# A change to a kernel

A Trainium2 kernel in Tile for eight cores. Each change is traced through the code before it is run; then its result is given, and at the end why.

## The inputs

From the reference program:

~~~python
kernel_name = 'mk_seq_postln_d1_jaxref_r8_56b916'
_drawn_inputs = setup_float32
def setup_float32(seed: int=0):
    np.random.seed(seed)
    _w = jnp.asarray
    def _L0_attn_setup():
        import jax, jax.numpy as jnp
        import numpy as np
        D_MODEL = 256
        N_QUERY = 4
        N_HEAD = 8
        D_HEAD = D_MODEL // (N_QUERY * N_HEAD)
        D_KV = D_HEAD * N_HEAD
        BATCH, SEQ = (2, 256)
        key = jax.random.key(0)
        ks = jax.random.split(key, 5)
        w_scale = 1.0 / np.sqrt(D_MODEL).astype(np.float32)
        x = jax.random.normal(ks[0], (BATCH, SEQ, D_MODEL), jnp.float32)
        Wq = jax.random.normal(ks[1], (D_MODEL, D_MODEL), jnp.float32) * w_scale
        Wk = jax.random.normal(ks[2], (D_KV, D_MODEL), jnp.float32) * w_scale
        Wv = jax.random.normal(ks[3], (D_KV, D_MODEL), jnp.float32) * w_scale
        memory = jax.random.normal(ks[4], (D_KV, D_KV), jnp.float32) * 0.02
        memory_norm = jnp.ones((D_KV, 1), jnp.float32)
        memory_weight = jnp.ones((1,), jnp.float32)
        return dict(x=x, Wq=Wq, Wk=Wk, Wv=Wv, memory=memory, memory_norm=memory_norm, memory_weight=memory_weight)
    _L0_attn_in = _L0_attn_setup()
    def _L0_ffn_setup():
        import jax, jax.numpy as jnp
        import numpy as np
        D_MODEL = 256
        D_EXPERT = 1024
        EPS = 1e-08
        def ternary_quant(w):
            scale = jnp.mean(jnp.abs(w)) + EPS
            q = jnp.clip(jnp.round(w / scale), -1.0, 1.0) * scale
            return w + jax.lax.stop_gradient(q - w)
        key = jax.random.key(0)
        k_x, k_up, k_gate, k_down = jax.random.split(key, 4)
        std_in = 1.0 / np.sqrt(D_MODEL)
        std_exp = 1.0 / np.sqrt(D_EXPERT)
        return {'x': jax.random.normal(k_x, (4, 256, D_MODEL), dtype=jnp.float32), 'W_up': jax.random.normal(k_up, (D_EXPERT, D_MODEL), dtype=jnp.float32) * std_in, 'W_gate': jax.random.normal(k_gate, (D_EXPERT, D_MODEL), dtype=jnp.float32) * std_in, 'W_down': jax.random.normal(k_down, (D_MODEL, D_EXPERT), dtype=jnp.float32) * std_exp}
    _L0_ffn_in = _L0_ffn_setup()
    _d = {'L0_attn_x': _L0_attn_in['x'], 'L0_attn_Wq': _L0_attn_in['Wq'], 'L0_attn_Wk': _L0_attn_in['Wk'], 'L0_attn_Wv': _L0_attn_in['Wv'], 'L0_attn_memory': _L0_attn_in['memory'], 'L0_attn_memory_norm': _L0_attn_in['memory_norm'], 'L0_attn_memory_weight': _L0_attn_in['memory_weight'], 'L0_ffn_W_up': _L0_ffn_in['W_up'], 'L0_ffn_W_gate': _L0_ffn_in['W_gate'], 'L0_ffn_W_down': _L0_ffn_in['W_down']}
    _x0 = _d['L0_attn_x']
    _d['L0_attn_x'] = jax.random.normal(jax.random.fold_in(jax.random.key(0), 1), (2, 1024, 256), dtype=_x0.dtype)
    del _x0
    return _d
def setup_float32(seed=0):
    import zlib
    import numpy as np
    out = dict(_drawn_inputs(seed))
    spreads = {'L0_attn_memory_norm': (1.0, 0.2)}
    factors = {}
    for name, (base, spread) in spreads.items():
        noise = np.random.default_rng([zlib.crc32(name.encode()), seed]).standard_normal(out[name].shape)
        drawn = base * np.exp(spread * noise) if base else spread * noise
        out[name] = jnp.asarray(drawn.astype(out[name].dtype))
    for name, factor in factors.items():
        out[name] = (out[name] * factor).astype(out[name].dtype)
    return out
def setup_inputs():
    return {k: jnp.asarray(v).astype(jnp.bfloat16) for k, v in setup_float32(0).items()}
~~~

## The kernel

This version passes the check below.

~~~python
import concourse.bass as bass
import concourse.tile as tile
from concourse import mybir
from concourse.libnrt import (
    PhysicalAddress,
    get_dma_mask_from_physical,
    logical_to_physical_core_id,
)
from concourse.masks import make_identity
FP32 = mybir.dt.float32
BF16 = mybir.dt.bfloat16
I32 = mybir.dt.int32
ALU = mybir.AluOpType
AF = mybir.ActivationFunctionType
AX = mybir.AxisListType
ENG = mybir.EngineType
NH, NQ, DH, D, T, E = 8, 4, 8, 256, 1024, 1024
SCALE = float(DH) ** -0.5
def input_shard_spec():
    return {"L0_attn_x": ("core_a", None, None)}
def compute(nc, tc, ins, yall, cp, wp, ppool, ps_o, ps_m):
    x = ins["L0_attn_x"]
    wq, wk, wv = ins["L0_attn_Wq"], ins["L0_attn_Wk"], ins["L0_attn_Wv"]
    mem, mnorm, mweight = ins["L0_attn_memory"], ins["L0_attn_memory_norm"], ins["L0_attn_memory_weight"]
    wup, wgate, wdown = ins["L0_ffn_W_up"], ins["L0_ffn_W_gate"], ins["L0_ffn_W_down"]
    V, S, P, G, SP = nc.vector, nc.scalar, nc.tensor, nc.gpsimd, nc.sync
    xs = cp.tile([128, 4, 2, D], BF16, name="xs")
    wqs = cp.tile([128, 2, D], BF16, name="wqs")
    wks = cp.tile([64, D], BF16, name="wks")
    wvs = cp.tile([64, D], BF16, name="wvs")
    mem2b = cp.tile([128, 2, 65], BF16, name="mem2b")
    mw = cp.tile([128, 1], BF16, name="mw")
    ident = cp.tile([128, 128], BF16, name="ident")
    wqp = cp.tile([128, 2, NQ, 2, 128], BF16, name="wqp")
    wkp = cp.tile([128, 2, 2, 128], BF16, name="wkp")
    va = cp.tile([128, 8, NH, DH + 1], BF16, name="va")
    ones = cp.tile([128, 128], FP32, name="ones")
    wut = cp.tile([128, 2, E], BF16, name="wut")
    wgt = cp.tile([128, 2, E], BF16, name="wgt")
    wdt = cp.tile([128, 8, D], BF16, name="wdt")
    S.dma_start(out=wqs[:], in_=wq[:, :].rearrange("(o p) d -> p o d", p=128))
    S.dma_start(out=wks[:], in_=wk[:, :])
    S.preload_act_table(AF.Exp)
    wz = cp.tile([128, 128], BF16, name="wz")
    V.memset(wz[:].bitcast(I32), 0)
    V.memset(wqp[:].bitcast(I32), 0)
    make_identity(nc, ident[:])
    G.memset(wkp[:], 0.0)
    G.dma_start(out=wvs[:], in_=wv[:, :])
    G.memset(va[:, :, :, DH : DH + 1], 1.0)
    G.memset(ones[:], 1.0)
    G.dma_start(out=mw[:], in_=mweight[None, :].to_broadcast([128, 1]))
    mem2 = cp.tile([128, 2, 65], FP32, name="mem2")
    G.memset(mem2b[:], 0.0)
    for o in range(2):
        G.dma_start(out=mem2b[o * 64 : o * 64 + 64, o, 0:64], in_=mem[:, :])
        G.dma_start(out=mem2b[o * 64 : o * 64 + 64, o, 64:65], in_=mnorm[:, :])
    G.tensor_copy(mem2[:], mem2b[:])
    j = SP.partition_id() & 3
    for c in range(4):
        off = ((j + c) & 3) * 256
        SP.dma_start(
            out=xs[:, c, :, :],
            in_=x[0, bass.ds(off, 256), :].rearrange("(t p) d -> p t d", p=128),
        )
    SP.dma_start_transpose(out=wut[:], in_=wup[:, :])
    SP.dma_start_transpose(out=wgt[:], in_=wgate[:, :])
    SP.dma_start_transpose(out=wdt[:], in_=wdown[:, :])
    wvt = cp.tile([128, 2, 64], BF16, name="wvt")
    xt = cp.tile([128, 8, 2, 128], BF16, name="xt")
    kp = cp.tile([128, 2, T], BF16, name="kp")
    qp = cp.tile([128, 2, 2, NQ, 128], BF16, name="qp")
    hpool = tc.tile_pool(name="ps_h", bufs=1, space=bass.MemoryType.PSUM)
    ps_h = hpool.__enter__()
    hb = [ps_h.tile([128, 512], FP32, name="hb%d" % n) for n in range(6)]
    ho = ps_o.tile([128, 512], FP32, name="ho", tag="o")
    wqT = [hb[n][:, 0:128].bitcast(BF16) for n in (0, 1)]
    xT = [hb[n][:, 0:128].bitcast(BF16).rearrange("p (dh t) -> p dh t", dh=2) for n in (2, 3)]
    q0 = [hb[n][:, 0:256] for n in (4, 5)]
    k0 = [hb[n][:, 128:256] for n in (0, 3)]
    wkT = ho[:, 0:64].bitcast(BF16).rearrange("p (dh q) -> p dh q", dh=2)
    hm = ps_m.tile([128, 512], FP32, name="m", tag="m")
    def warm_head(n):
        for _ in range(n):
            P.matmul(hm[:, 0:128], wz[:], wz[:], start=True, stop=True)
    warm_head(19)
    for dh in range(2):
        for o in range(2):
            P.transpose(
                wqT[dh][:, o * 128 : (o + 1) * 128], wqs[:, o, dh * 128 : (dh + 1) * 128], ident[:]
            )
    wqp_v = wqp[:].rearrange("p dh q g (r i) -> p dh (q g r) i", r=4)
    V.tensor_copy(wqp_v[:, 0, :, 0:8], wqT[0].rearrange("p (n i) -> p n i", i=8))
    S.copy(wqp_v[:, 1, :, 0:8], wqT[1].rearrange("p (n i) -> p n i", i=8))
    wqc = cp.tile([128, 2, D], BF16, name="wqc")
    G.tensor_copy(wqc[:].rearrange("p dh (n i) -> p dh n i", i=8), wqp_v[:, :, :, 0:8])
    for dh in range(2):
        P.transpose(wkT[:, dh, :], wks[:, dh * 128 : (dh + 1) * 128], ident[0:64, 0:64])
    V.tensor_copy(
        wkp[:].rearrange("p dh g (r i) -> p (dh g r) i", r=4)[:, :, 0:8],
        wkT.rearrange("p dh (n i) -> p (dh n) i", i=8),
    )
    warm_head(4)
    def x_transpose(dst, c, t):
        for dh in range(2):
            P.transpose(dst[:, dh, :], xs[:, c, t, dh * 128 : (dh + 1) * 128], ident[:])
    def k_proj(dst, g, lo, n):
        for dh in range(2):
            P.matmul(
                dst.rearrange("p (t s) -> p t s", t=n),
                wkp[:, dh, g, :],
                xt[:, lo : lo + n, dh, :],
                start=dh == 0,
                stop=dh == 1,
            )
    def q_proj(dst, g, b, qs=range(NQ)):
        for k, q in enumerate(qs):
            for dh in range(2):
                P.matmul(
                    dst[:, k * 128 : (k + 1) * 128],
                    wqp[:, dh, q, g, :],
                    xt[:, b, dh, :],
                    start=dh == 0,
                    stop=dh == 1,
                )
    def v_proj(dst, c):
        for t in range(2):
            for dh in range(2):
                P.matmul(
                    dst[:, t * 64 : (t + 1) * 64],
                    xt[:, c * 2 + t, dh, :],
                    wvt[:, dh, :],
                    start=dh == 0,
                    stop=dh == 1,
                )
    def v_evac(src, c):
        V.tensor_copy(
            va[:, 2 * c : 2 * c + 2, :, 0:8], src.rearrange("p (t h i) -> p t h i", t=2, h=NH)
        )
    x_transpose(xT[0], 0, 0)
    x_transpose(xT[1], 0, 1)
    S.copy(xt[:, 0], xT[0])
    V.tensor_copy(xt[:, 1], xT[1])
    warm_head(4)
    k_proj(k0[0], 0, 0, 1)
    q_proj(q0[0], 0, 0, (0, 1))
    V.tensor_copy(kp[:, 0, 0:128], k0[0])
    q_proj(q0[1], 0, 0, (2, 3))
    k_proj(k0[1], 0, 1, 1)
    V.tensor_copy(qp[:, 0, 0, 0:2, :], q0[0].rearrange("p (q s) -> p q s", q=2))
    S.copy(qp[:, 0, 0, 2:4, :], q0[1].rearrange("p (q s) -> p q s", q=2))
    V.tensor_copy(kp[:, 0, 128:256], k0[1])
    hpool.__exit__(None, None, None)
    order = [
        (t, h) for c in range(4) for g in range(2) for t in (2 * c, 2 * c + 1) for h in range(4 * g, 4 * g + 4)
    ]
    units = [(0, t, h) for t, h in order]
    units += [(1, t, h) for t in range(8) for h in range(4)]
    left = {4: 0, 5: 0, 6: 0, 7: 0}
    for hs in ((4, 5, 6), (7, 4, 5), (6, 7, 4), (5, 6, 7), (4, 5, 6), (7, 4, 5), (4, 6, 7), (4, 5, 6)) + (
        (4, 5, 7),
        (5, 6, 7),
        (6, 7),
    ):
        for h in hs:
            units.append((1, left[h], h))
            left[h] += 1
    groups = [units[u : u + 3] for u in range(0, len(units), 3)]
    NG = len(groups)
    sc, pts, ops = {}, {}, {}
    spool = tc.tile_pool(name="ps_s", bufs=2, space=bass.MemoryType.PSUM, reuse_waits="tile")
    ps_s = spool.__enter__()
    def scores(i):
        sc[i] = ps_s.tile([128, 1536], FP32, name="sps", tag="s")
        for k, (b, t, h) in enumerate(groups[i]):
            g, r = h // 4, h % 4
            P.matmul(
                sc[i][:, k * 512 : (k + 1) * 512],
                kp[32 * r : 32 * r + 32, g, t * 128 : (t + 1) * 128],
                qp[32 * r : 32 * r + 32, g, b, :, :],
                start=True,
                stop=True,
            )
    def expo(i):
        n = len(groups[i]) * 512
        pts[i] = ppool.tile([128, 1536], BF16, name="pt")
        S.activation(pts[i][:, 0:n], sc[i][:, 0:n], AF.Exp, scale=SCALE)
    def pv(i, only=None):
        for k, (b, t, h) in enumerate(groups[i]):
            if only is not None and b != only:
                continue
            first = b not in ops
            if first:
                ops[b] = ps_o.tile([128, 512], FP32, name="ops", tag="o")
            for q in range(NQ):
                o = (h * NQ + q) * (DH + 1)
                P.matmul(
                    ops[b][:, o : o + DH + 1],
                    pts[i][:, k * 512 + q * 128 : k * 512 + (q + 1) * 128],
                    va[:, t, h, :],
                    start=first and q == 0,
                    stop=t == 7,
                    skip_group_check=True,
                )
    scores(0)
    m = ps_m.tile([128, 512], FP32, name="m", tag="m")
    k_proj(m[:, 0:256], 1, 0, 2)
    V.tensor_copy(kp[:, 1, 0:256], m[:, 0:256])
    scores(1)
    for n, pool in ((0, ps_o), (1, ps_m)):
        q1 = pool.tile([128, 512], FP32, name="q1", tag="o" if n == 0 else "m")
        q_proj(q1, 1, 0, (2 * n, 2 * n + 1))
        V.tensor_copy(
            qp[:, 1, 0, 2 * n : 2 * n + 2, :], q1[:, 0:256].rearrange("p (q s) -> p q s", q=2)
        )
    slots = {i: [] for i in range(NG)}
    def xchunk(c, vc, wv_too=False):
        mm = ps_m.tile([128, 512], FP32, name="m", tag="m")
        xTc = mm[:, 0:256].bitcast(BF16).rearrange("p (t dh s) -> p t dh s", t=2, dh=2)
        wvT = mm[:, 384:448].bitcast(BF16).rearrange("p (dh q) -> p dh q", dh=2)
        if vc is not None:
            v_proj(mm[:, 256:384], vc)
        if wv_too:
            for dh in range(2):
                P.transpose(wvT[:, dh, :], wvs[:, dh * 128 : (dh + 1) * 128], ident[0:64, 0:64])
        if c is not None:
            for t in range(2):
                x_transpose(xTc[:, t], c, t)
            V.tensor_copy(xt[:, 2 * c : 2 * c + 2], xTc)
        if wv_too:
            V.tensor_copy(wvt[:], wvT)
        if vc is not None:
            v_evac(mm[:, 256:384], vc)
    def kchunk(c, g, vc=None):
        mm = ps_m.tile([128, 512], FP32, name="m", tag="m")
        if vc is not None:
            v_proj(mm[:, 256:384], vc)
        k_proj(mm[:, 0:256], g, 2 * c, 2)
        if vc is not None:
            v_evac(mm[:, 256:384], vc)
        V.tensor_copy(kp[:, g, c * 256 : (c + 1) * 256], mm[:, 0:256])
    slots[0].append(lambda: xchunk(1, None, True))
    slots[1].append(lambda: kchunk(1, 0, 0))
    slots[2].append(lambda: kchunk(1, 1))
    slots[4].append(lambda: xchunk(2, 1))
    slots[5].append(lambda: kchunk(2, 0))
    slots[6].append(lambda: kchunk(2, 1))
    slots[8].append(lambda: xchunk(3, 2))
    slots[9].append(lambda: kchunk(3, 0))
    slots[10].append(lambda: kchunk(3, 1, 3))
    def qb(g):
        mm = ps_m.tile([128, 512], FP32, name="m", tag="m")
        q_proj(mm, g, 1)
        V.tensor_copy(qp[:, g, 1, :, :], mm[:].rearrange("p (q s) -> p q s", q=NQ))
    slots[13].append(lambda: qb(0))
    slots[14].append(lambda: qb(1))
    sg = cp.tile([128, 2, 256], FP32, name="sg")
    qe = cp.tile([128, 2, 256], FP32, name="qe")
    base = cp.tile([128, 2, D], FP32, name="base")
    wmix = cp.tile([128, 1], FP32, name="wmix")
    wcmp = cp.tile([128, 1], FP32, name="wcmp")
    held = {}
    def qc():
        mm = ps_m.tile([128, 512], FP32, name="m", tag="m")
        held["qc"] = mm
        for o in range(2):
            for dh in range(2):
                P.matmul(
                    mm[:, o * 256 : (o + 1) * 256].rearrange("p (t s) -> p t s", t=2),
                    wqc[:, dh, o * 128 : (o + 1) * 128],
                    xt[:, 0:2, dh, :],
                    start=dh == 0,
                    stop=dh == 1,
                )
    def elu():
        mm = held["qc"][:].rearrange("p (o s) -> p o s", o=2)
        th = cp.tile([128, 1], FP32, name="th")
        S.activation(th[:], mw[:], AF.Tanh, scale=0.5)
        S.activation(qe[:], mm, AF.Exp)
        V.tensor_scalar(wmix[:], th[:], 0.5, 0.5, ALU.mult, ALU.add)
        V.tensor_scalar(wcmp[:], th[:], -0.5, 0.5, ALU.mult, ALU.add)
        V.tensor_scalar(qe[:], qe[:], 1.0, -1.0, ALU.min, ALU.add)
        V.scalar_tensor_tensor(sg[:], mm, 0.0, qe[:], ALU.max, ALU.add)
    def amem_half(b, o):
        if o == 0:
            held["am"] = ps_m.tile([128, 512], FP32, name="m", tag="m")
        P.matmul(
            held["am"][:, o * 130 : (o + 1) * 130],
            sg[:, o, b * 128 : (b + 1) * 128],
            mem2[:].rearrange("p o f -> p (o f)"),
            start=True,
            stop=True,
        )
    def amem(b):
        amem_half(b, 1)
        av = held["am"][:, 0:260].rearrange("p (q f) -> p q f", q=NQ)
        rd = wp.tile([128, NQ], FP32, name="rd")
        V.reciprocal(rd[:], av[:, :, 64])
        V.tensor_scalar(rd[:], rd[:], wmix[:], None, ALU.mult)
        bv = base[:, b, :].rearrange("p (h q i) -> p q h i", h=NH, q=NQ)
        V.tensor_tensor(
            bv,
            av[:, :, 0:64].rearrange("p q (h i) -> p q h i", h=NH),
            rd[:].unsqueeze(2).unsqueeze(3).to_broadcast([128, NQ, NH, DH]),
            ALU.mult,
        )
        V.tensor_tensor(bv, bv, xs[:, 0, b, :].rearrange("p (q h i) -> p q h i", q=NQ, h=NH), ALU.add)
    slots[15].append(qc)
    slots[17].append(elu)
    for b in range(2):
        slots[18 + 2 * b].append(lambda b=b: amem_half(b, 0))
        slots[19 + 2 * b].append(lambda b=b: amem(b))
    red = cp.tile([128, 12], FP32, name="red")
    scl = cp.tile([128, 3], FP32, name="scl")
    thr = cp.tile([128, 3], FP32, name="thr")
    nthr = cp.tile([128, 3], FP32, name="nthr")
    hsu = cp.tile([128, 1], FP32, name="hsu")
    call = cp.tile([128, 1], FP32, name="call")
    sgd = cp.tile([128, 1], FP32, name="sgd")
    wts = (wut, wgt, wdt)
    tu = cp.tile([128, 2, E], BF16, name="tu")
    tg = cp.tile([128, 2, E], BF16, name="tg")
    td = cp.tile([128, 8, D], BF16, name="td")
    terns = (tu, tg, td)
    def flat(t):
        return t[:].rearrange("p a b -> p (a b)")
    def abs_piece(k, i):
        V.tensor_reduce(
            red[:, k * 4 + i : k * 4 + i + 1],
            flat(wts[k])[:, i * 512 : (i + 1) * 512],
            AX.X,
            ALU.add,
            apply_absolute_value=True,
        )
    for n, s0 in enumerate((3, 3, 4, 5, 6, 7, 7, 8, 9, 10, 11, 11)):
        slots[s0].append(lambda n=n: abs_piece(n // 4, n % 4))
    def scales():
        mm = ps_m.tile([128, 512], FP32, name="m", tag="m")
        P.matmul(mm[:, 0:12], ones[:], red[:], start=True, stop=True)
        V.tensor_reduce(scl[:], mm[:, 0:12].rearrange("p (k i) -> p k i", k=3), AX.X, ALU.add)
        V.tensor_scalar(scl[:], scl[:], 1.0 / (D * E), 1e-8, ALU.mult, ALU.add)
        V.tensor_scalar(thr[:], scl[:], 0.5, None, ALU.mult)
        V.tensor_scalar(nthr[:], scl[:], -0.5, None, ALU.mult)
        V.tensor_copy(hsu[:], thr[:, 0:1])
        V.tensor_tensor(sgd[:], scl[:, 1:2], scl[:, 2:3], ALU.mult)
        V.tensor_tensor(call[:], sgd[:], hsu[:], ALU.mult)
    def ternary(k, i):
        n = wts[k].shape[1] if k < 2 else 4
        if k < 2:
            w, o = wts[k][:, :, i * 512 : (i + 1) * 512], terns[k][:, :, i * 512 : (i + 1) * 512]
        else:
            w, o = wts[k][:, i * 4 : (i + 1) * 4, :], terns[k][:, i * 4 : (i + 1) * 4, :]
        neg = wp.tile([128, 1024], BF16, name="neg")
        nv = neg[:].rearrange("p (a b) -> p a b", a=n)
        V.tensor_scalar(nv, w, nthr[:, k : k + 1], None, ALU.is_lt)
        V.tensor_scalar(o, w, thr[:, k : k + 1], None, ALU.is_gt)
        V.tensor_tensor(o, o, nv, ALU.subtract)
    slots[12].append(scales)
    for s0, k, i in ((13, 0, 0), (15, 1, 0), (16, 0, 1), (20, 1, 1), (28, 2, 0), (30, 2, 1)):
        slots[s0].append(lambda k=k, i=i: ternary(k, i))
    eps = cp.tile([128, 1], FP32, name="eps")
    G.memset(eps[:], 1e-5)
    def rstd_act(st, tag, meanwhile=None):
        ag = wp.tile([128, 2], FP32, name="ag" + tag)
        v = wp.tile([128, 1], FP32, name="v" + tag)
        r = wp.tile([128, 1], FP32, name="yc" + tag)
        V.bn_aggr(ag[:], st)
        S.activation(v[:], ag[:, 1:2], AF.Sqrt, bias=eps[:])
        if meanwhile is not None:
            meanwhile()
        V.reciprocal(r[:], v[:])
        return ag, r
    def rstd(st, tag):
        ag = wp.tile([128, 2], FP32, name="ag" + tag)
        v = wp.tile([128, 1], FP32, name="v" + tag)
        w = wp.tile([128, 1], FP32, name="w" + tag)
        y0 = wp.tile([128, 1], FP32, name="ya" + tag)
        y1 = wp.tile([128, 1], FP32, name="yb" + tag)
        y2 = wp.tile([128, 1], FP32, name="yc" + tag)
        a0 = wp.tile([128, 1], FP32, name="aa" + tag)
        a1 = wp.tile([128, 1], FP32, name="ab" + tag)
        V.bn_aggr(ag[:], st)
        V.tensor_scalar(v[:], ag[:, 1:2], 1e-5, None, ALU.add)
        V.tensor_scalar(
            y0[:].bitcast(I32), v[:].bitcast(I32), -0.5, float(0x5F3759DF), ALU.mult, ALU.add
        )
        V.tensor_scalar(w[:], v[:], 0.0625, None, ALU.mult)
        V.scalar_tensor_tensor(a0[:], y0[:], v[:], y0[:], ALU.mult, ALU.mult)
        V.scalar_tensor_tensor(y1[:], a0[:], -3.0, y0[:], ALU.add, ALU.mult)
        V.scalar_tensor_tensor(a1[:], y1[:], w[:], y1[:], ALU.mult, ALU.mult)
        V.scalar_tensor_tensor(y2[:], a1[:], -0.75, y1[:], ALU.add, ALU.mult)
        return ag, y2
    rec_all = cp.tile([128, 2, NQ * NH], FP32, name="rec_all")
    class Tail:
        def __init__(self, b, silu=False):
            self.t = {}
            self.silu = silu
            self.dps = None
            self.rstd = rstd_act if silu else rstd
            self.xr = None
            self.rec, self.base, self.y = rec_all[:, b, :], base[:, b, :], yall[:, b, :]
        def norm1_part(self, o, h0=0, h1=NH, st0=0):
            if self.xr is None:
                self.xr = wp.tile([128, D], FP32, name="xr")
                self.st = wp.tile([128, 18], FP32, name="sta")
                self.c = 0
            lo, hi, m = h0 * NQ, h1 * NQ, (h1 - h0) * NQ
            rec = self.rec[:, lo:hi]
            ov = o.rearrange("p (n e) -> p n e", e=DH + 1)[:, lo:hi, :]
            xr = self.xr[:, lo * DH : hi * DH]
            V.reciprocal(rec, ov[:, :, DH])
            V.scalar_tensor_tensor(
                xr.rearrange("p (n i) -> p n i", i=DH),
                ov[:, :, 0:DH],
                wcmp[:],
                rec.unsqueeze(2).to_broadcast([128, m, DH]),
                ALU.mult,
                ALU.mult,
            )
            V.tensor_tensor(xr, xr, self.base[:, lo * DH : hi * DH], ALU.add)
            if st0 is not None:
                xs0 = self.xr[:, st0 * NQ * DH : hi * DH]
                V.bn_stats(self.st[:, 6 * self.c : 6 * self.c + 6], xs0)
                self.c += 1
        def norm1_apply(self, d):
            V.tensor_scalar(
                d.rearrange("p (q h i) -> p h q i", q=NQ, h=NH),
                self.xr[:].rearrange("p (h q i) -> p h q i", q=NQ, h=NH),
                self.ag[:, 0:1],
                self.r[:],
                ALU.subtract,
                ALU.mult,
            )
        def norm1_b(self, *meanwhile):
            self.ag, self.r = self.rstd(self.st[:, 0 : 6 * self.c], "a", *meanwhile)
            self.x1b = wp.tile([128, D], BF16, name="x1b")
            self.norm1_apply(self.x1b[:])
        def norm1_x(self):
            self.x1 = wp.tile([128, D], FP32, name="x1")
            self.norm1_apply(self.x1[:])
        def trans(self):
            tps = ps_m.tile([128, 512], FP32, name="m", tag="m")
            tv = tps[:, 0:128].bitcast(BF16)
            for dh in range(2):
                P.transpose(
                    tv[:, dh * 128 : (dh + 1) * 128], self.x1b[:, dh * 128 : (dh + 1) * 128], ident[:]
                )
            self.x1t = wp.tile([128, 2, 128], BF16, name="x1t")
            V.tensor_copy(self.x1t[:], tv.rearrange("p (a s) -> p a s", a=2))
            self.hid = wp.tile([128, 8, 128], BF16, name="hid")
            return tps
        def up(self, e0, n):
            f = ps_m.tile([128, 512], FP32, name="m", tag="m")
            u, g = f[:, 0 : n * 128], f[:, 256 : 256 + n * 128]
            self.up_part(tu, e0, n, u)
            self.up_part(tg, e0, n, g)
            self.t[e0] = (u, g)
        def up_part(self, w, e0, n, dst):
            for k in range(n):
                for dh in range(2):
                    P.matmul(
                        dst[:, k * 128 : (k + 1) * 128],
                        w[:, dh, (e0 + k) * 128 : (e0 + k + 1) * 128],
                        self.x1t[:, dh, :],
                        start=dh == 0,
                        stop=dh == 1,
                    )
        def act(self, e0, n=2):
            u, g = self.t[e0]
            t = wp.tile([128, 512], FP32, name="t", bufs=4)
            tv = t[:, 0 : n * 128]
            if self.silu:
                S.activation(tv, u, AF.Silu, scale=scl[:, 0:1])
            else:
                S.activation(tv, u, AF.Tanh, scale=hsu[:])
                V.scalar_tensor_tensor(tv, tv, 1.0, u, ALU.add, ALU.mult)
            V.tensor_tensor(
                self.hid[:, e0 : e0 + n, :].rearrange("p a s -> p (a s)"), tv, g, ALU.mult
            )
        def down(self, ks):
            if 0 in ks and self.dps is None:
                self.dps = ps_m.tile([128, 512], FP32, name="m", tag="m")
            for k in ks:
                P.matmul(
                    self.dps[:, 0:256], self.hid[:, k, :], td[:, k, :], start=k == 0, stop=k == 7
                )
        def norm2(self):
            z = wp.tile([128, D], FP32, name="z")
            V.scalar_tensor_tensor(
                z[:], self.dps[:, 0:256], (sgd if self.silu else call)[:], self.x1[:], ALU.mult, ALU.add
            )
            st = wp.tile([128, 6], FP32, name="stb")
            V.bn_stats(st[:], z[:])
            ag, r = self.rstd(st[:], "b")
            V.tensor_scalar(self.y, z[:], ag[:, 0:1], r[:], ALU.subtract, ALU.mult)
    ta, tb = Tail(0), Tail(1, silu=True)
    def warm(n):
        mm = ps_m.tile([128, 512], FP32, name="m", tag="m")
        for _ in range(n):
            P.matmul(mm[:], tu[:, 0, 0:128], tu[:, 0, 0:512], start=True, stop=True)
    slots[26].append(lambda: check0(ta.trans()))
    for n in range(4):
        slots[27 + 2 * n].append(lambda n=n: ta.up(2 * n, 2))
        slots[28 + 2 * n].insert(0, lambda n=n: ta.act(2 * n))
        slots[35 + n].append(lambda n=n: ta.down((2 * n, 2 * n + 1)))
    slots[38].append(ta.norm2)
    ok = cp.tile([128, 2 * NQ * NH], FP32, name="ok")
    flag, flag0 = (cp.tile([1, 1], I32, name=n) for n in ("flag", "flag0"))
    def safe_rows(b):
        low = wp.tile([128, NQ * NH], FP32, name="low")
        o = ok[:, b * NQ * NH : (b + 1) * NQ * NH]
        G.tensor_scalar(low[:], rec_all[:, b, :], 1e20, None, ALU.is_le)
        G.tensor_scalar(o, rec_all[:, b, :], 1e-20, None, ALU.is_ge)
        G.tensor_tensor(o, o, low[:], ALU.mult)
    def count(n, ns):
        P.matmul(ns[0:1, 0:n], ones[:, 0:1], ok[:, 0:n], start=True, stop=True)
    def total(n, dst, ns):
        with nc.allow_low_precision(reason="integer counts, exact"):
            V.tensor_reduce(dst[:], ns[0:1, 0:n], AX.X, ALU.add)
    def check0(tps):
        safe_rows(0)
        count(32, tps[:, 256:512])
        total(32, flag0, tps[:, 256:512])
    yield
    for i in range(NG):
        expo(i)
        if i + 2 < NG:
            scores(i + 2)
        for f in slots[i]:
            f()
        if 2 <= i <= 16:
            pv(i - 2)
        if i == 22:
            pv(21, only=0)
            ta.norm1_part(ops[0][:, 0:288])
            ta.norm1_b()
            ta.norm1_x()
        elif 16 <= i <= NG - 3:
            if i == 23:
                pv(21, only=1)
            pv(i - 1)
        if i == NG - 2:
            pv(i - 1)
        if i == NG - 1:
            pv(i - 1)
            tb.norm1_part(ops[1][:, 0:288], 5, 6, 4)
            pv(i)
        if i == 36:
            tb.norm1_part(ops[1][:, 0:288], 0, 4)
        if i == NG - 2:
            tb.norm1_part(ops[1][:, 0:288], 4, 5, None)
        if i == 40:
            yield nc.values_load(flag0[0:1, 0:1], engines=(ENG.Pool,), min_val=0, max_val=4096)
    def recompute(ps_f):
        kf = cp.tile([8, NH, T], BF16, name="kf")
        qf = cp.tile([8, NH, 2, NQ * 128], BF16, name="qf")
        kv = kf[:].rearrange("p (g r) t -> p g r t", g=2)
        qv = qf[:].rearrange("p (g r) b s -> p g r b s", g=2)
        for r in range(4):
            rows = slice(32 * r, 32 * r + 8)
            SP.dma_start(out=kv[:, :, r, :], in_=kp[rows, :, :])
            SP.dma_start(out=qv[:, :, r, :, :], in_=qp[rows].rearrange("p g b q s -> p g b (q s)"))
        kfl = kf[:].rearrange("p h t -> p (h t)")
        qfl = qf[:].rearrange("p h b s -> p (h b s)")
        vfl = va[:].rearrange("p t h e -> p t (h e)")
        with tc.For_i(0, 2) as b:
            osb = cp.tile([128, NQ * NH * (DH + 1)], FP32, name="osb")
            with tc.For_i(0, NH) as h:
                for q in range(NQ):
                    sp = ps_f.tile([128, 1024], FP32, name="sp")
                    for n in range(2):
                        P.matmul(
                            sp[:, n * 512 : (n + 1) * 512],
                            qfl[:, bass.ds(h * 1024 + b * 512 + q * 128, 128)],
                            kfl[:, bass.ds(h * 1024 + n * 512, 512)],
                            start=True,
                            stop=True,
                        )
                    mx = wp.tile([128, 1], FP32, name="fmx")
                    V.tensor_reduce(mx[:], sp[:], AX.X, ALU.max)
                    V.tensor_scalar(mx[:], mx[:], -SCALE, None, ALU.mult)
                    pr = wp.tile([128, 1024], BF16, name="fpr")
                    S.activation(pr[:], sp[:], AF.Exp, scale=SCALE, bias=mx[:])
                    tp = ps_f.tile([128, 1024], BF16, name="tp")
                    for t in range(8):
                        ts = slice(t * 128, (t + 1) * 128)
                        P.transpose(tp[:, ts], pr[:, ts], ident[:])
                    pT = wp.tile([128, 1024], BF16, name="fpT")
                    V.tensor_copy(pT[:], tp[:])
                    po = ps_f.tile([128, 512], FP32, name="po")
                    for t in range(8):
                        P.matmul(
                            po[:, 0 : DH + 1],
                            pT[:, t * 128 : (t + 1) * 128],
                            vfl[:, t, bass.ds(h * (DH + 1), DH + 1)],
                            start=t == 0,
                            stop=t == 7,
                        )
                    V.tensor_copy(
                        osb[:, bass.ds(h * NQ * (DH + 1) + q * (DH + 1), DH + 1)], po[:, 0 : DH + 1]
                    )
            tl = Tail(0)
            tl.base = base[:].rearrange("p b d -> p (b d)")[:, bass.ds(b * D, D)]
            tl.y = yall[:].rearrange("p b d -> p (b d)")[:, bass.ds(b * D, D)]
            tl.norm1_part(osb[:])
            tl.norm1_b()
            tl.norm1_x()
            tl.trans()
            for e0 in range(0, 8, 2):
                tl.up(e0, 2)
                tl.act(e0)
            tl.down(range(8))
            tl.norm2()
        for name in ("xr", "ag", "r", "x1b"):
            V.tensor_copy(getattr(tb, name)[:], getattr(tl, name)[:])
    spool.__exit__(None, None, None)
    S.preload_act_table_set("sqrt_and_others")
    tb.norm1_part(ops[1][:, 0:288], 6, 8, 6)
    safe_rows(1)
    warm(3)
    nsafe = ps_m.tile([128, 512], FP32, name="m", tag="m")
    count(64, nsafe)
    tb.norm1_b(lambda: total(64, flag, nsafe))
    S.preload_act_table_set("silu_and_others")
    warm(3)
    nok = nc.values_load(flag[0:1, 0:1], min_val=0, max_val=8192)
    with tc.If(nok < 8192, preferred_fallthrough_block=False):
        with tc.tile_pool(name="ps_f", bufs=1, space=bass.MemoryType.PSUM) as ps_f:
            recompute(ps_f)
    tpool = tc.tile_pool(name="ps_t", bufs=1, space=bass.MemoryType.PSUM, reuse_waits="tile")
    ps_t = tpool.__enter__()
    tb.trans()
    tb.norm1_x()
    tb.dps = ps_o.tile([128, 512], FP32, name="fo", tag="o")
    f = [ps_t.tile([128, 512], FP32, name="f%d" % n) for n in range(6)]
    for k, (e0, n) in enumerate(((0, 2), (2, 4), (6, 2))):
        tb.up_part(tu, e0, n, f[2 * k])
        if k == 1:
            tb.up_part(tg, 0, 2, f[1])
    tb.up_part(tg, 2, 4, f[3])
    tb.up_part(tg, 6, 2, f[5])
    for k, (e0, n) in enumerate(((0, 2), (2, 4), (6, 2))):
        tb.t[e0] = (f[2 * k][:, 0 : n * 128], f[2 * k + 1][:, 0 : n * 128])
        tb.act(e0, n)
        tb.down(range(e0, e0 + n))
    S.preload_act_table_set("sqrt_and_others")
    tb.norm2()
    tpool.__exit__(None, None, None)
def kernel(tc, ins, outs):
    nc = tc.nc
    out = outs[0]
    with (
        tc.tile_pool(name="const", bufs=1) as cp,
        tc.tile_pool(name="work", bufs=2) as wp,
        tc.tile_pool(name="pp", bufs=5) as ppool,
        tc.tile_pool(name="ps_o", bufs=1, space=bass.MemoryType.PSUM) as ps_o,
        tc.tile_pool(name="ps_m", bufs=1, space=bass.MemoryType.PSUM) as ps_m,
    ):
        recv = cp.tile([128, 2, 8, D], BF16, name="recv")
        yall = cp.tile([128, 2, D], BF16, name="yall")
        out_v = out[:, :, :].flatten_outer_dims().rearrange("(r b p) d -> p b r d", b=2, p=128)
        with (
            tc.manual_schedule(engines={ENG.PE, ENG.Activation, ENG.DVE, ENG.Pool, ENG.SP}),
        ):
            stages = compute(nc, tc, ins, yall, cp, wp, ppool, ps_o, ps_m)
            next(stages)
            with tc.collective(replica_groups=[list(range(8))], shared_outs=[recv[:]], sems=2) as cc:
                nok0 = next(stages)
                gather(tc, cc, 0, nok0, nc, out_v, recv, yall)
                for _ in stages:
                    pass
                gather(tc, cc, 1, nok0, nc, out_v, recv, yall)
def gather(tc, cc, b, nok0, nc, out_v, recv, yall):
    for arm in tc.SwitchCoreId([ENG.Pool, ENG.SP] + ([ENG.Activation] if b else [])):
        node = arm.pa.node_id
        rank = arm.logical % 8
        root = logical_to_physical_core_id(arm.logical - rank, node, trn_type="TRN2")
        if rank == 0:
            if b == 0:
                cc.wait_entry_barrier(synchronizes=[recv[:]])
            else:
                for bb in (1, 0):
                    nc.scalar.dma_start(out=out_v[:, bb, 0, :], in_=yall[:, bb, :])
            total = 0
            for rr in range(1, 8):
                src = logical_to_physical_core_id(arm.logical + rr, node, trn_type="TRN2")
                total += bin(get_dma_mask_from_physical(src, root)).count("1")
            cc.wait_inc(cc.sems[b], total, acquire=[recv[:, b]])
            nc.sync.dma_start(out=out_v[:, b, 1:8, :], in_=recv[:, b, 1:8, :])
        else:
            me = arm.pa.phys
            pa = PhysicalAddress.from_phys(root, node_id=node)
            def send(bb):
                cc.remote_dma(
                    recv[:, bb, rank, :],
                    yall[:, bb, :],
                    remote_sem=cc.sems[bb],
                    pid=pa.pnc,
                    routing_id=pa.rid,
                    dma_engine_mask=get_dma_mask_from_physical(me, root),
                )
            if b == 0:
                with tc.If(nok0 >= 4096):
                    send(0)
                cc.rebase()
            else:
                send(1)
                with tc.If(nok0 < 4096):
                    send(0)
~~~

## The check

Each version is built for the chip and then run in the instruction-level simulator with its race detector on. The run must end, and the outputs must be finite and agree with the reference within bounds. A version can fail by a data race, a semaphore race, a deadlock, NaN or inf, wrong values, a read of memory that it has not written, or a refusal by the build. The simulator fills memory that was never written with NaN and refuses most reads of bytes that still belong to an earlier tile. Tile gives a tile its slot at its first write; tiles of one tag take their slots in the order in which the code first writes them, while other ready work may be reordered; a deadlock over slots is found when the kernel is built.

## Change 1, to the kernel above

~~~diff
--- before.py
+++ after.py
@@ -252,7 +252,7 @@
         mm = ps_m.tile([128, 512], FP32, name="m", tag="m")
         q_proj(mm, g, 1)
         V.tensor_copy(qp[:, g, 1, :, :], mm[:].rearrange("p (q s) -> p q s", q=NQ))
-    slots[13].append(lambda: qb(0))
+    slots[12].append(lambda: qb(0))
     slots[14].append(lambda: qb(1))
     sg = cp.tile([128, 2, 256], FP32, name="sg")
     qe = cp.tile([128, 2, 256], FP32, name="qe")
@@ -260,18 +260,17 @@
     wmix = cp.tile([128, 1], FP32, name="wmix")
     wcmp = cp.tile([128, 1], FP32, name="wcmp")
     held = {}
-    def qc():
-        mm = ps_m.tile([128, 512], FP32, name="m", tag="m")
-        held["qc"] = mm
-        for o in range(2):
-            for dh in range(2):
-                P.matmul(
-                    mm[:, o * 256 : (o + 1) * 256].rearrange("p (t s) -> p t s", t=2),
-                    wqc[:, dh, o * 128 : (o + 1) * 128],
-                    xt[:, 0:2, dh, :],
-                    start=dh == 0,
-                    stop=dh == 1,
-                )
+    def qc(o):
+        if o == 0:
+            held["qc"] = ps_m.tile([128, 512], FP32, name="m", tag="m")
+        for dh in range(2):
+            P.matmul(
+                held["qc"][:, o * 256 : (o + 1) * 256].rearrange("p (t s) -> p t s", t=2),
+                wqc[:, dh, o * 128 : (o + 1) * 128],
+                xt[:, 0:2, dh, :],
+                start=dh == 0,
+                stop=dh == 1,
+            )
     def elu():
         mm = held["qc"][:].rearrange("p (o s) -> p o s", o=2)
         th = cp.tile([128, 1], FP32, name="th")
@@ -305,11 +304,12 @@
             ALU.mult,
         )
         V.tensor_tensor(bv, bv, xs[:, 0, b, :].rearrange("p (q h i) -> p q h i", q=NQ, h=NH), ALU.add)
-    slots[15].append(qc)
-    slots[17].append(elu)
+    slots[15].append(lambda: qc(0))
+    slots[16].append(lambda: qc(1))
+    slots[18].append(elu)
     for b in range(2):
-        slots[18 + 2 * b].append(lambda b=b: amem_half(b, 0))
-        slots[19 + 2 * b].append(lambda b=b: amem(b))
+        slots[19 + 2 * b].append(lambda b=b: amem_half(b, 0))
+        slots[20 + 2 * b].append(lambda b=b: amem(b))
     red = cp.tile([128, 12], FP32, name="red")
     scl = cp.tile([128, 3], FP32, name="scl")
     thr = cp.tile([128, 3], FP32, name="thr")
@@ -355,31 +355,22 @@
         V.tensor_scalar(nv, w, nthr[:, k : k + 1], None, ALU.is_lt)
         V.tensor_scalar(o, w, thr[:, k : k + 1], None, ALU.is_gt)
         V.tensor_tensor(o, o, nv, ALU.subtract)
-    slots[12].append(scales)
-    for s0, k, i in ((13, 0, 0), (15, 1, 0), (16, 0, 1), (20, 1, 1), (28, 2, 0), (30, 2, 1)):
+    slots[13].append(scales)
+    for s0, k, i in ((13, 0, 0), (15, 1, 0), (16, 0, 1), (17, 1, 1), (19, 2, 0), (28, 2, 1)):
         slots[s0].append(lambda k=k, i=i: ternary(k, i))
     eps = cp.tile([128, 1], FP32, name="eps")
     G.memset(eps[:], 1e-5)
-    def rstd_act(st, tag, meanwhile=None):
-        ag = wp.tile([128, 2], FP32, name="ag" + tag)
+    def sqrt_act(ag, tag):
         v = wp.tile([128, 1], FP32, name="v" + tag)
-        r = wp.tile([128, 1], FP32, name="yc" + tag)
-        V.bn_aggr(ag[:], st)
         S.activation(v[:], ag[:, 1:2], AF.Sqrt, bias=eps[:])
-        if meanwhile is not None:
-            meanwhile()
-        V.reciprocal(r[:], v[:])
-        return ag, r
-    def rstd(st, tag):
-        ag = wp.tile([128, 2], FP32, name="ag" + tag)
+        return v
+    def rstd(ag, r, tag):
         v = wp.tile([128, 1], FP32, name="v" + tag)
         w = wp.tile([128, 1], FP32, name="w" + tag)
         y0 = wp.tile([128, 1], FP32, name="ya" + tag)
         y1 = wp.tile([128, 1], FP32, name="yb" + tag)
-        y2 = wp.tile([128, 1], FP32, name="yc" + tag)
         a0 = wp.tile([128, 1], FP32, name="aa" + tag)
         a1 = wp.tile([128, 1], FP32, name="ab" + tag)
-        V.bn_aggr(ag[:], st)
         V.tensor_scalar(v[:], ag[:, 1:2], 1e-5, None, ALU.add)
         V.tensor_scalar(
             y0[:].bitcast(I32), v[:].bitcast(I32), -0.5, float(0x5F3759DF), ALU.mult, ALU.add
@@ -388,16 +379,18 @@
         V.scalar_tensor_tensor(a0[:], y0[:], v[:], y0[:], ALU.mult, ALU.mult)
         V.scalar_tensor_tensor(y1[:], a0[:], -3.0, y0[:], ALU.add, ALU.mult)
         V.scalar_tensor_tensor(a1[:], y1[:], w[:], y1[:], ALU.mult, ALU.mult)
-        V.scalar_tensor_tensor(y2[:], a1[:], -0.75, y1[:], ALU.add, ALU.mult)
-        return ag, y2
+        V.scalar_tensor_tensor(r, a1[:], -0.75, y1[:], ALU.add, ALU.mult)
     rec_all = cp.tile([128, 2, NQ * NH], FP32, name="rec_all")
+    zs = cp.tile([128, 2, D], FP32, name="zs")
+    ags = cp.tile([128, 2, 2], FP32, name="ags")
+    rs = cp.tile([128, 2], FP32, name="rs")
     class Tail:
         def __init__(self, b, silu=False):
             self.t = {}
             self.silu = silu
             self.dps = None
-            self.rstd = rstd_act if silu else rstd
             self.xr = None
+            self.z, self.ag2, self.r2 = zs[:, b, :], ags[:, b, :], rs[:, b : b + 1]
             self.rec, self.base, self.y = rec_all[:, b, :], base[:, b, :], yall[:, b, :]
         def norm1_part(self, o, h0=0, h1=NH, st0=0):
             if self.xr is None:
@@ -431,8 +424,16 @@
                 ALU.subtract,
                 ALU.mult,
             )
-        def norm1_b(self, *meanwhile):
-            self.ag, self.r = self.rstd(self.st[:, 0 : 6 * self.c], "a", *meanwhile)
+        def norm1_b(self, meanwhile=None):
+            self.ag = wp.tile([128, 2], FP32, name="aga")
+            self.r = wp.tile([128, 1], FP32, name="yca")
+            V.bn_aggr(self.ag[:], self.st[:, 0 : 6 * self.c])
+            if self.silu:
+                v = sqrt_act(self.ag[:], "a")
+                meanwhile()
+                V.reciprocal(self.r[:], v[:])
+            else:
+                rstd(self.ag[:], self.r[:], "a")
             self.x1b = wp.tile([128, D], BF16, name="x1b")
             self.norm1_apply(self.x1b[:])
         def norm1_x(self):
@@ -484,28 +485,28 @@
                 P.matmul(
                     self.dps[:, 0:256], self.hid[:, k, :], td[:, k, :], start=k == 0, stop=k == 7
                 )
-        def norm2(self):
-            z = wp.tile([128, D], FP32, name="z")
+        def norm2_stats(self):
             V.scalar_tensor_tensor(
-                z[:], self.dps[:, 0:256], (sgd if self.silu else call)[:], self.x1[:], ALU.mult, ALU.add
-            )
-            st = wp.tile([128, 6], FP32, name="stb")
-            V.bn_stats(st[:], z[:])
-            ag, r = self.rstd(st[:], "b")
-            V.tensor_scalar(self.y, z[:], ag[:, 0:1], r[:], ALU.subtract, ALU.mult)
+                self.z, self.dps[:, 0:256], (sgd if self.silu else call)[:], self.x1[:], ALU.mult, ALU.add
+            )
+            self.st2 = wp.tile([128, 6], FP32, name="stb")
+            V.bn_stats(self.st2[:], self.z)
+        def norm2_apply(self):
+            V.tensor_scalar(self.y, self.z, self.ag2[:, 0:1], self.r2, ALU.subtract, ALU.mult)
     ta, tb = Tail(0), Tail(1, silu=True)
     def warm(n):
         mm = ps_m.tile([128, 512], FP32, name="m", tag="m")
         for _ in range(n):
             P.matmul(mm[:], tu[:, 0, 0:128], tu[:, 0, 0:512], start=True, stop=True)
-    slots[26].append(lambda: check0(ta.trans()))
+    slots[26].append(ta.trans)
     for n in range(4):
         slots[27 + 2 * n].append(lambda n=n: ta.up(2 * n, 2))
-        slots[28 + 2 * n].insert(0, lambda n=n: ta.act(2 * n))
-        slots[35 + n].append(lambda n=n: ta.down((2 * n, 2 * n + 1)))
-    slots[38].append(ta.norm2)
+        slots[29 + 2 * n].insert(0, lambda n=n: ta.act(2 * n))
+        slots[36 + n].append(lambda n=n: ta.down((2 * n, 2 * n + 1)))
+    slots[39].append(ta.norm2_stats)
+    slots[39].append(lambda: V.bn_aggr(ta.ag2, ta.st2[:]))
     ok = cp.tile([128, 2 * NQ * NH], FP32, name="ok")
-    flag, flag0 = (cp.tile([1, 1], I32, name=n) for n in ("flag", "flag0"))
+    flag = cp.tile([1, 1], I32, name="flag")
     def safe_rows(b):
         low = wp.tile([128, NQ * NH], FP32, name="low")
         o = ok[:, b * NQ * NH : (b + 1) * NQ * NH]
@@ -517,24 +518,15 @@
     def total(n, dst, ns):
         with nc.allow_low_precision(reason="integer counts, exact"):
             V.tensor_reduce(dst[:], ns[0:1, 0:n], AX.X, ALU.add)
-    def check0(tps):
-        safe_rows(0)
-        count(32, tps[:, 256:512])
-        total(32, flag0, tps[:, 256:512])
     yield
     for i in range(NG):
         expo(i)
         if i + 2 < NG:
             scores(i + 2)
-        for f in slots[i]:
-            f()
         if 2 <= i <= 16:
             pv(i - 2)
         if i == 22:
             pv(21, only=0)
-            ta.norm1_part(ops[0][:, 0:288])
-            ta.norm1_b()
-            ta.norm1_x()
         elif 16 <= i <= NG - 3:
             if i == 23:
                 pv(21, only=1)
@@ -545,12 +537,17 @@
             pv(i - 1)
             tb.norm1_part(ops[1][:, 0:288], 5, 6, 4)
             pv(i)
+        for f in slots[i]:
+            f()
+        if i == 22:
+            ta.norm1_part(ops[0][:, 0:288])
+            ta.norm1_b()
+            ta.norm1_x()
+            safe_rows(0)
         if i == 36:
             tb.norm1_part(ops[1][:, 0:288], 0, 4)
         if i == NG - 2:
             tb.norm1_part(ops[1][:, 0:288], 4, 5, None)
-        if i == 40:
-            yield nc.values_load(flag0[0:1, 0:1], engines=(ENG.Pool,), min_val=0, max_val=4096)
     def recompute(ps_f):
         kf = cp.tile([8, NH, T], BF16, name="kf")
         qf = cp.tile([8, NH, 2, NQ * 128], BF16, name="qf")
@@ -601,7 +598,9 @@
                     )
             tl = Tail(0)
             tl.base = base[:].rearrange("p b d -> p (b d)")[:, bass.ds(b * D, D)]
-            tl.y = yall[:].rearrange("p b d -> p (b d)")[:, bass.ds(b * D, D)]
+            tl.z = zs[:].rearrange("p b d -> p (b d)")[:, bass.ds(b * D, D)]
+            tl.ag2 = ags[:].rearrange("p b d -> p (b d)")[:, bass.ds(b * 2, 2)]
+            tl.r2 = rs[:, bass.ds(b, 1)]
             tl.norm1_part(osb[:])
             tl.norm1_b()
             tl.norm1_x()
@@ -610,7 +609,9 @@
                 tl.up(e0, 2)
                 tl.act(e0)
             tl.down(range(8))
-            tl.norm2()
+            tl.norm2_stats()
+            V.bn_aggr(tl.ag2, tl.st2[:])
+            rstd(tl.ag2, tl.r2, "b")
         for name in ("xr", "ag", "r", "x1b"):
             V.tensor_copy(getattr(tb, name)[:], getattr(tl, name)[:])
     spool.__exit__(None, None, None)
@@ -621,6 +622,8 @@
     nsafe = ps_m.tile([128, 512], FP32, name="m", tag="m")
     count(64, nsafe)
     tb.norm1_b(lambda: total(64, flag, nsafe))
+    va_ = sqrt_act(ta.ag2, "b")
+    V.reciprocal(ta.r2, va_[:])
     S.preload_act_table_set("silu_and_others")
     warm(3)
     nok = nc.values_load(flag[0:1, 0:1], min_val=0, max_val=8192)
@@ -631,6 +634,8 @@
     ps_t = tpool.__enter__()
     tb.trans()
     tb.norm1_x()
+    ta.norm2_apply()
+    yield
     tb.dps = ps_o.tile([128, 512], FP32, name="fo", tag="o")
     f = [ps_t.tile([128, 512], FP32, name="f%d" % n) for n in range(6)]
     for k, (e0, n) in enumerate(((0, 2), (2, 4), (6, 2))):
@@ -644,7 +649,10 @@
         tb.act(e0, n)
         tb.down(range(e0, e0 + n))
     S.preload_act_table_set("sqrt_and_others")
-    tb.norm2()
+    tb.norm2_stats()
+    V.bn_aggr(tb.ag2, tb.st2[:])
+    V.reciprocal(tb.r2, sqrt_act(tb.ag2, "b")[:])
+    tb.norm2_apply()
     tpool.__exit__(None, None, None)
 def kernel(tc, ins, outs):
     nc = tc.nc
@@ -665,12 +673,12 @@
             stages = compute(nc, tc, ins, yall, cp, wp, ppool, ps_o, ps_m)
             next(stages)
             with tc.collective(replica_groups=[list(range(8))], shared_outs=[recv[:]], sems=2) as cc:
-                nok0 = next(stages)
-                gather(tc, cc, 0, nok0, nc, out_v, recv, yall)
+                next(stages)
+                gather(tc, cc, 0, nc, out_v, recv, yall)
                 for _ in stages:
                     pass
-                gather(tc, cc, 1, nok0, nc, out_v, recv, yall)
-def gather(tc, cc, b, nok0, nc, out_v, recv, yall):
+                gather(tc, cc, 1, nc, out_v, recv, yall)
+def gather(tc, cc, b, nc, out_v, recv, yall):
     for arm in tc.SwitchCoreId([ENG.Pool, ENG.SP] + ([ENG.Activation] if b else [])):
         node = arm.pa.node_id
         rank = arm.logical % 8
@@ -690,20 +698,11 @@
         else:
             me = arm.pa.phys
             pa = PhysicalAddress.from_phys(root, node_id=node)
-            def send(bb):
-                cc.remote_dma(
-                    recv[:, bb, rank, :],
-                    yall[:, bb, :],
-                    remote_sem=cc.sems[bb],
-                    pid=pa.pnc,
-                    routing_id=pa.rid,
-                    dma_engine_mask=get_dma_mask_from_physical(me, root),
-                )
-            if b == 0:
-                with tc.If(nok0 >= 4096):
-                    send(0)
-                cc.rebase()
-            else:
-                send(1)
-                with tc.If(nok0 < 4096):
-                    send(0)
+            cc.remote_dma(
+                recv[:, b, rank, :],
+                yall[:, b, :],
+                remote_sem=cc.sems[b],
+                pid=pa.pnc,
+                routing_id=pa.rid,
+                dma_engine_mask=get_dma_mask_from_physical(me, root),
+            )
~~~

### Trace

1. The hunks in order.
   - `qb(0)` moves from slot 13 to 12 (tag "m", `qp[:,0,1]`).
   - `qc` splits into `qc(0)` at 15 and `qc(1)` at 16, sharing one "m" tile. `elu` moves to 18, and the `amem` pieces to 19..22.
   - `scales` moves to 13. Ternary pieces go to 13, 15, 16, 17, 19, 28.
   - `rstd_act` becomes `sqrt_act`. `rstd` takes its destination as an argument. `zs`, `ags` and `rs` are new const tiles.
   - `norm1_b` is inlined, and `norm2` splits into stats and apply.
   - `act` moves to 29+2n, `down` to 36+n, stats and aggregation to 39. `check0` and `flag0` go.
   - In the loop, slots run after `pv`. `safe_rows(0)` moves to i=22, and the yield at 40 goes.
   - `recompute` writes `zs`/`ags`/`rs` and no longer `yall`. Batch 0's root is taken before the `If`, its apply and the yield come after it.
   - `gather` sends unconditionally. The two `If`s and `cc.rebase()` go.

2. Loop length: `units` is 64 + 32 + (8·3 + 3 + 3 + 2 = 32) = 128, so NG = 43 and slots run 0..42. Every slot index used (at most 39) exists.

3. Does `pv`, now ahead of the slots, read `va` before it is written? `v_evac` for c=0 is in `slots[1]`; `pv(0)` is at i=2. For c=1 it is in slot 4, and units 16.. begin in group 5, whose `pv` is at i=7. For c=2 it is in slot 8; unit 32 is in group 10, at i=12. For c=3 it is in slot 10; unit 48 is group 16, at i=17. `scores` kept its place before the slots, so its `kp` reads are unaffected. `qp[:,0,1]` is first needed by group 21 (unit 64), scored at i=19, against slots 12 and 14. All writers precede their readers.

4. Tag "m" has one slot, so interleaved tiles would wedge. Slots 12..16 give `qb(0)`, `scales`, `qb(1)`, then the `qc` tile, written at 15 and 16 and read by `elu` at 18. Slots 16, 17 and 18 allocate no other "m" tile; ternary uses only `neg` from `wp`. `am` for b=0 is written at 19 and 20, b=1 at 21 and 22, each read before the next is first written. `trans` comes at 26 and `up(0)` at 27. Slot 29 holds `act(0)` at index 0, then `up(2)`; slots 31 and 33 repeat this. `act(6)` at 35 precedes `down` at 36, which first writes `dps`, read at 39. The next "m" tile is `warm` after the loop. No cycle forms.

5. `qc(1)` starts a group in the bank holding `qc(0)`'s result. The Trainium skill's PSUM page states that `first_mm` clears bits and not data. `qc(0)` ended with `stop=dh == 1` and nothing accumulates into it later, so its columns survive.

6. Values at moved points: `slots[13].append(scales)` precedes the loop that appends ternary (0,0), so `thr` is ready. The last `abs_piece` is at 11. `tu`/`tg` finish at 17 before `up` at 27. `td` halves come at 19 and 28 before `down` at 36. `wmix`/`wcmp` from `elu` at 18 precede `amem` at 20 and `norm1_part` at 22. `amem(1)` is in `slots[22]`, and the `norm1` lines run after the slots in that trip; in any case batch 0 needs `base[:,0]`, finished at 20.

7. `ops` has one "o" slot. At i=22 `pv(21, only=0)` closes batch 0 and `ta.norm1_part` reads it. At i=23 `pv(21, only=1)` first writes `ops[1]`, so the release comes from earlier DVE reads. Slots 22 wait only on DVE `amem` work queued earlier. The early `tb.norm1_part` calls at 36 and 41 stay after the same `pv` calls.

8. Who writes the new tiles? `ta.z` and `ta.st2` come from `norm2_stats` in slot 39, after the final `down((6,7))`, appended earlier to that slot. Then `bn_aggr` fills `ags[:,0]`. `sqrt_act(ta.ag2, "b")` and `V.reciprocal(ta.r2, va_[:])` follow. `ta.norm2_apply()` reads all three and writes `yall[:,0]`. For batch 1, stats, aggregation, reciprocal and apply come in order at the end. The operands in the new tiles are SBUF views of shapes [128,256], [128,2] and [128,1], legal on VectorE; `eps` is set.

9. Does the fallback lose results? It writes `zs`, `ags` and `rs` at `b`, then batch 0's apply follows the `If`, so both paths reach `yall[:,0]`. Batch 1's values are rewritten by `tb`. `rstd(tl.ag2, tl.r2, "b")` slices `ag[:, 1:2]` of an already dynamic view, as `self.base[:, lo*DH:...]` does on `tl.base`. `tl` has `silu` False, so `meanwhile=None` is never called. `tl.r`, `tl.ag`, `tl.xr` and `tl.x1b` still exist for the copies into `tb`.

10. Work tags with two buffers: `aga`, `yca`, `xr` and `x1b` go to `ta`, `tb`, `tl`, the third taking `ta`'s finished slot. `x1` goes to `ta`, `tl`, `tb`; `ta.x1` is last read at slot 39. `vb` serves `va_`, `tl` and the final root, with `va_` dead after its reciprocal. `zs` replaces two 1 KiB `z` buffers, so SBUF growth is negligible.

11. `safe_rows(0)` writes `ok[:,0:32]` on GpSimd at i=22 from `rec_all[:,0]`, filled by the reciprocal just before. `count(64, nsafe)` reads it after both halves. Later `rec_all` writes in `recompute` are ordered after it by tile tracking. Only `flag` is loaded.

12. Generator protocol: the first `next` stops before the loop, the second after `ta.norm2_apply()`, and the `for` drains the rest. `next(stages)` no longer returns a register, and no line uses one.

13. Collective: each of seven senders issues one `remote_dma` to `sems[0]` and later one to `sems[1]`. The root sums mask bits over the same seven and waits on `cc.sems[b]` per batch. Counts match without the conditionals. `recv[:,0]` and `recv[:,1]` are disjoint, and `acquire` covers each. `yall[:,0]` is complete before the first send and unwritten afterwards.

14. Does removing `cc.rebase()` leave something unsettled? It followed a conditional send, so the two paths differed in issued DMAs; that condition is gone with it. Its body is not printed. The `If` with loops now sits between collective entry and `wait_entry_barrier`; how the builder treats that is likewise not printed. The crossbar transposes feed `abs_piece`, hence `scales` and the `yall` values that are sent, so they finish long before the sends.

15. Forecast: no unwritten read, slot cycle or count mismatch was found. The riskiest new access is the unconditional send of `yall[:,0]` after the fallback block, closed by `ta.norm2_apply()` standing before the `yield` that leads to `gather(..., 0, ...)`. What remains is the unseen collective bookkeeping. The version should pass.

Verdict before the run: it passes the check (chance of passing: 77 in 100).

### Result

The version passed the check.

## Why change 1 passed

A near version read memory that it had not written, or went out of bounds:

~~~text
concourse.bass_interp.WorkerFailure: Worker process crashed during simulation: 1 (exit code 1), 2 (exit code 1), 3 (exit code 1), 4 (exit code 1), 5 (exit code 1), 6 (exit code 1), 7 (exit code 1), 8 (exit code 1)
Worker 1 raised RuntimeError: Attempt to read data for sbuf tensor ok_282 (id: 49) accessed memory that's partially uninitialized
(The other workers' errors are in this exception's `raised`, and on stderr.)
~~~

From that version to this one:

~~~diff
--- before.py
+++ after.py
@@ -544,4 +544,5 @@
             ta.norm1_b()
             ta.norm1_x()
+            safe_rows(0)
         if i == 36:
             tb.norm1_part(ops[1][:, 0:288], 0, 4)
~~~

The place most easily broken was the safety count. The change deletes `check0`, whose first line was `safe_rows(0)`, the only call that filled the batch 0 half of `ok`. Yet `count(64, nsafe)` stayed, and its matmul reads `ok[:, 0:n]` with n = 64, so columns 0 to 31 still needed a writer.

The added `safe_rows(0)` after `ta.norm1_x()` in the i == 22 block supplies it. With b = 0 it writes `ok[:, 0:32]` from `rec_all[:, 0, :]`, which the reciprocal in `ta.norm1_part` has just filled. `safe_rows(1)` after the loop fills columns 32 to 63, and only then does `count(64, nsafe)` run.

The near version differs by that one line. All eight workers crashed, and the one error printed, worker 1's, names `ok_282` as "partially uninitialized", which fits 32 written columns out of the 64 read. The message names no instruction; the count matmul is the reader by elimination, since the only other read of `ok` in that version is in `safe_rows(1)`, of columns it has just written. The rule that a read of unwritten bytes is refused comes from the check and the message.

The sends hold too: `ta.norm2_apply()` writes `yall[:, 0, :]` after the `If`, before the `yield` that leads to the first gather.

On a chip. No chip run of this version is shown, and a pass in the simulator leaves that open.

The trace in hindsight. The forecast was right. Step 11 decided it: it names the writer of `ok[:,0:32]`, its source and the later `count(64, nsafe)`.

Step 7 is false in "Slots 22 wait only on DVE `amem` work queued earlier": slot 22 runs `amem(1)`, which calls `amem_half(b, 1)`, a TensorE matmul, before its VectorE work. No cycle follows, as that matmul needs only `sg`, `mem2` and the open "am" tile.

Step 9 argued the dynamic slices only from the precedent of `tl.base`, and step 14 left the collective's bookkeeping open. The pass settles that the build accepts both. The recompute branch was not shown to be taken, so whether its values are right is not shown.

To carry over. When a change deletes a helper that filled part of a buffer and a later full-width read stays, check that every column of that read still has a writer placed before it.
